# A change to a kernel

A Trainium2 kernel in raw Bass. Each change is traced through the code before it is run; then its result is given, and at the end why.

## The inputs

From the reference program:

~~~python
kernel_name = 'mk_perceiver_d2_seqx_r8_75a08e'
~~~

The reference program's inputs, by name, type and shape:

~~~text
x: float32 [8, 32, 256]
ctx_2048: float32 [8, 512, 256]
mask_BxS2_bk0: bool [8, 512]
L0_xattn_ln_w: float32 [256]
L0_xattn_ln_b: float32 [256]
L0_xattn_wq: float32 [2048, 256]
L0_xattn_wq_scale: float32 []
L0_xattn_q_in_scale: float32 [256]
L0_xattn_wqx: float32 [2048, 256]
L0_xattn_wqx_scale: float32 []
L0_xattn_qx_in_scale: float32 [256]
L0_xattn_wk: float32 [1024, 256]
L0_xattn_wk_scale: float32 []
L0_xattn_k_in_scale: float32 [256]
L0_xattn_wv: float32 [1024, 256]
L0_xattn_wv_scale: float32 []
L0_xattn_v_in_scale: float32 [256]
L0_xattn_w_kv_x: float32 [2048, 256]
L0_xattn_qln_w: float32 [128]
L0_xattn_qln_b: float32 [128]
L0_xattn_kln_w: float32 [128]
L0_xattn_kln_b: float32 [128]
L0_xattn_qxln_w: float32 [128]
L0_xattn_qxln_b: float32 [128]
L0_xattn_kxln_w: float32 [128]
L0_xattn_kxln_b: float32 [128]
L0_xattn_wproj: float32 [256, 4096]
L0_xattn_proj_w_scale: float32 []
L0_xattn_proj_in_scale: float32 []
L0_xattn_proj_smooth: float32 [4096]
L0_attn_Wxproj: float32 [129, 256]
L0_attn_Winproj: float32 [64, 256]
L0_attn_Woutproj: float32 [256, 64]
L0_attn_conv_w: float32 [256, 1, 4]
L0_attn_conv_b: float32 [256]
L0_attn_A_log: float32 [64]
L0_attn_D: float32 [256]
L0_ffn_Wr: float32 [256, 8]
L0_ffn_Wg: float32 [8, 256, 256]
L0_ffn_Wu: float32 [8, 256, 256]
L0_ffn_Wd: float32 [8, 256, 256]
L1_attn_Wq: float32 [256, 256]
L1_attn_Wk: float32 [256, 64]
L1_attn_Wv: float32 [256, 64]
L1_attn_Wo: float32 [256, 256]
L1_ffn_lut: float32 [16]
L1_ffn_gate_idx: int32 [688, 256]
L1_ffn_up_idx: int32 [688, 256]
L1_ffn_down_idx: int32 [256, 688]
~~~

## The kernel

This version passes the check below. Parts that the changes do not touch are left out, as marked.

~~~python
from contextlib import ExitStack
import concourse.bass as bass
from concourse import mybir
fp32 = mybir.dt.float32
fp32r = mybir.dt.float32r
bf16 = mybir.dt.bfloat16
u16 = mybir.dt.uint16
u8 = mybir.dt.uint8
i32 = mybir.dt.int32
ALU = mybir.AluOpType
ACT = mybir.ActivationFunctionType
AX = mybir.AxisListType.X
DS = bass.DynSlice
B, S, C, NK = 8, 32, 256, 512
T = B * S
TT, CT, KT = T // 128, C // 128, NK // 128
# ... lines 17 to 24 left out
INTER, IPAD = 688, 768
IT = IPAD // 128
LUTN = 16
NLUT = 3 * CT * IPAD
# ... lines 29 to 32 left out
for _name, _w in [("ln_w", CT), ("ln_b", CT), ("in_scale", 4 * CT), ("qln_w", 1), ("qln_b", 1), ("kln_w", 1),
                  ("kln_b", 1), ("qxln_w", 1), ("qxln_b", 1), ("kxln_w", 1), ("kxln_b", 1), ("smooth", 2 * NH),
                  ("conv_w", 4 * CT), ("conv_b", CT), ("ssm_d", CT), ("w_scale", 4), ("proj_w_scale", 1),
                  ("proj_in_scale", 1), ("lut", LUTN), ("a_log", 1)]:
    COL[_name] = slice(_n, _n + _w)
# ... lines 38 to 40 left out
for _name, _w in [("ident", 128), ("ones", 128), ("center", 128), ("mixed", S), ("cos", S), ("sin", S), ("iota", LUTN)]:
    CONST[_name] = slice(_n, _n + _w)
# ... lines 43 to 45 left out
WORDS = [
# ... lines 47 to 61 left out
    ("lutw", NLUT, LOOP, LATE, "xs"), ("luttmp", 3 * CT * IPAD, LOOP, LATE),
    ("idx", NLUT // 4, LOOP, LATE), ("low_bit", NLUT // 4, LOOP, LATE),
    ("keysT", CT * B * NK, TAIL, LATE), ("mask", 2 * TT * NK, TAIL, LATE),
    ("h", TT * C, TAIL, LATE), ("hT", CT * T, TAIL, LATE), ("maskraw", TT * NK // 4, TAIL, TAIL),
# ... lines 66 to 68 left out
    ("ffn", 2 * IT * T, LATE, LATE), ("rot", 2 * 512 + 2 * 2 * 128 + 2 * 256 + 2 * C, LATE, LATE),
# ... lines 70 to 96 left out
def build(nc, io, out):
    ctx = ExitStack()
    with ctx:
# ... lines 100 to 111 left out
        PS = ctx.enter_context(nc.psum_tensor("PS", [128, 4096], fp32))
# ... lines 113 to 127 left out
        def bank(n, *dims):
            v = PS[:, n * 512:(n + 1) * 512]
            if len(dims) == 2:
                return v[:, 0:dims[0] * dims[1]].rearrange("p (a b) -> p a b", a=dims[0])
            if len(dims) == 3:
                return v[:, 0:dims[0] * dims[1] * dims[2]].rearrange("p (a b c) -> p a b c", a=dims[0], b=dims[1])
            return v
# ... lines 135 to 155 left out
        lut_gap = small(LUTN // 2)
# ... lines 157 to 167 left out
        h, hT = buf("h", TT, C), buf("hT", CT, T)
# ... lines 169 to 199 left out
        lut_added = [sem("lut_added0"), sem("lut_added1"), sem("lut_added2")]
# ... lines 201 to 217 left out
        def stats(dve, step, n, srcs, k):
            for i, src in enumerate(srcs):
# ... lines 220 to 275 left out
        idx = buf("idx", 3, CT * IPAD, dtype=u8)
        lutt = buf("luttmp", 3, CT * IPAD)
        low_bit = buf("low_bit", 3, CT * IPAD, dtype=u8)
        idx_raw = buf("luttmp", 3, CT * IPAD, dtype=i32)
        lutw = buf("lutw", 3, CT * IPAD)
# ... lines 281 to 292 left out
        def keep_clock(n, nb):
            for _ in range(n):
                nc.tensor.matmul(bank(nb), busy[:, 0:128], busy, start=True, stop=True)
        def loop_pe(pe, turn, mix_core, scores_core):
# ... lines 297 to 380 left out
            def project_core(parts):
# ... lines 382 to 384 left out
                for part in parts:
                    pe.wait_ge(catc_ready, part + 1)
                    for i in range(4 * part, 4 * part + 4):
                        for j in range(TT):
                            last = nc.tensor.matmul(o[:, j, :], catc[:, i, j * 128:j * 128 + 128], wpc[:, i, :],
                                                    start=i == 0 and j == 0, stop=i == NH - 1, skip_group_check=True)
# ... lines 391 to 534 left out
        def leaf(act, k, m):
# ... lines 536 to 539 left out
            else:
                act.wait_ge(lut_added[m], 16 * (k - 1))
            nc.scalar.activation(lutt[:, m, :], low_bit[:, m, :], ACT.Identity, scale=lut_gap[:, k:k + 1],
                                 bias=col("lut", 2 * k)).then_inc(lut_leaf, 1)
        def term(dve, k, m):
            dve.wait_ge(lut_leaf, 3 * k + m + 1)
            nc.vector.scalar_tensor_tensor(lutt[:, m, :] if k else lutw[:, m, :], idx[:, m, :], float(2 * k),
                                           lutt[:, m, :], ALU.is_equal, ALU.mult).then_inc(lut_term, 1)
        def add_terms(pool, k):
            for m in range(3):
                pool.wait_ge(lut_term, 3 * k + m + 1)
                pool.dma_start(lutw[:, m, :], lutt[:, m, :], accum_op=ALU.add).then_inc(lut_added[m], 16)
# ... lines 552 to 566 left out
        def loop_dve(dve, self_step, quantize_core):
# ... lines 568 to 682 left out
            def quantize_values(p, hf):
                heads = slice(8 * hf, 8 * hf + 8)
# ... lines 685 to 732 left out
            quantize_heads(6, 4, slice(0, NH))
            dve.wait_ge(pctx, 16)
            for hf in range(2):
                heads = slice(8 * hf, 8 * hf + 8)
# ... lines 737 to 739 left out
            for hf in range(2):
                dve.wait_ge(v_full, 8 + hf)
                quantize_heads(7, 7 if hf else 3, slice(8 * hf, 8 * hf + 8))
# ... lines 743 to 747 left out
            nc.vector.memset(nt[:, 29:30], 0.0).then_inc(loop_over, 1)
        keysT_all, keys_all = buf("keysT", CT, B, NK), buf("keys", B, KT, C)
        o_ = [0]
        def ssm(*dims):
            n = 1
            for d in dims:
                n *= d
            view = buf("moe", *dims, skip=o_[0])
            o_[0] += n
            return view
        w_ssm, w_ssmo = buf("ssmw", CT, 4 * SSM), buf("ssmw", C, skip=4 * CT * SSM)[0:SSM, :]
        hpad, xc, diagD = buf("hpad", CT, B, S + 3), ssm(CT, T), ssm(CT, 128)
        sx, sy, sz, su, sa = (ssm(T)[0:SSM, :] for _ in range(5))
        wr = buf("ssmw", CT, NE, skip=4 * CT * SSM + C)
        assert o_[0] <= 2 * 2 * CT * T, o_
        wgu = [buf(name, 2, CT * C, skip=2 * k * CT * C) for name in ("gu_a", "gu_b") for k in range(2)]
        wdn = buf("down", NE, CT * C)
        wgu_lo = [buf(name, 2, CT * C, skip=2 * k * CT * C, dtype=fp32r) for name in ("gu_a", "gu_b") for k in range(2)]
        wgu_hi = [buf("gu_hi", 2, CT * C, skip=2 * k * CT * C, dtype=fp32r) for k in range(2)]
        hT_hi, hT_lo = buf("hT_hi", CT, T, dtype=fp32r), buf("hT_lo", CT, T, dtype=fp32r)
        hT_hi_ready, hT_split, gu_hi_ready, gu_split = (sem(n) for n in (
            "hT_hi_ready", "hT_split", "gu_hi_ready", "gu_split"))
        sg = [buf("moe", CT, T, skip=2 * k * CT * T) for k in range(2)]
        am = [buf("moe", CT, T, skip=(2 * k + 1) * CT * T) for k in range(2)]
        mask = buf("mask", TT, NK)
        negm = buf("mask", TT, NK, skip=TT * NK)
        mask_u8 = buf("maskraw", TT, NK, dtype=u8)
        mask_raw = buf("maskraw", TT, NK // 4, dtype=i32)
        pr = buf("probs", TT, NK)
        pT = buf("probs", TT, KT * 128, skip=TT * NK)
        r_ = [0]
        def rot(*dims):
            n = 1
            for d in dims:
                n *= d
            view = buf("rot", *dims, skip=r_[0])
            r_[0] += n
            return view
        wq_r, wk_r, wv_r, wo_r = rot(CT, 512), rot(2 * CT, 128), rot(CT, 256), rot(2, C)
        qr = buf("rotact", 4, T)
        kr, kt2 = buf("rotact", T, skip=2048), buf("rotact", T, skip=2304)
        vr = buf("rotact", TT, 256, skip=2560)
        rs_ = buf("probs", 32, 32)
        rp_ = buf("rotact", 32, 32, skip=3072)
        oT = buf("probs", 2, T, skip=1024)
        sgf, hm = buf("ffn", IT, T), buf("ffn", IT, T, skip=IT * T)
        ld_w = {n: sem("ld_" + n) for n in ("ssm", "keysT", "keys", "mask", "rot")}
        ld_e, ld_down = [sem(f"ld_experts{n}") for n in range(4)], sem("ld_down")
        x_ready, turned, hT_ready, diag_d, hpad_zero = (sem(n) for n in (
            "x_ready", "turned", "hT_ready", "diag_d", "hpad_zero"))
        ssm_p, conv_ready, ssm_x, soft_in, soft_out, decay, hm_ready, ssm_out_full = (sem(n) for n in (
            "ssm_p", "conv_ready", "ssm_x", "soft_in", "soft_out", "decay", "hm_ready", "ssm_out_full"))
        route_full, gap_ready, gap_exp, gu_full, silu_ready, act_ready, down_full, moe_added = (sem(n) for n in (
            "route_full", "gap_ready", "gap_exp", "gu_full", "silu_ready", "act_ready", "down_full", "moe_added"))
        mask_ready, sc_full, sc_shift, sc_exp, pt_full, pt_ready, read_full = (sem(n) for n in (
            "mask_ready", "sc_full", "sc_shift", "sc_exp", "pt_full", "pt_ready", "read_full"))
        qkv_full, rot_ready, v_ready, rsc_full, rsc_shift, rsc_exp, rp_ready, rmix_full, oT_ready, wo_full = (
            sem(n) for n in ("qkv_full", "rot_ready", "v_ready", "rsc_full", "rsc_shift", "rsc_exp", "rp_ready",
                             "rmix_full", "oT_ready", "wo_full"))
        ffn_full, ffn_silu, ffn_ready, ffn_out, stored = (sem(n) for n in (
            "ffn_full", "ffn_silu", "ffn_ready", "ffn_out", "stored"))
        oT_ready_act, pt_ready_act = sem("oT_ready_act"), sem("pt_ready_act")
        XC = {"proj": 1, "ssm": 3, "moe": 5, "read": 7, "rot": 9, "ffn": 11}
        ITEMS = [(e, (0, 1)) for e in range(NE - 2)] + [(e, (j,)) for j in range(TT) for e in (NE - 2, NE - 1)]
        def tokens(halves):
            return slice(128 * halves[0], 128 * halves[-1] + 128)
        def same_place(n):
# ... lines 815 to 825 stand in the diff
            sp.dma_start(w_ssm, io["ssm_in"]).then_inc(ld_w["ssm"], 16)
            sp.dma_start(w_ssmo, io["ssm_out"]).then_inc(ld_w["ssm"], 16)
            sp.dma_start(wr, io["router"]).then_inc(ld_w["ssm"], 16)
            sp.wait_ge(kx_full, 64)
            for e in range(4):
                sp.dma_start(wgu[e], io["gate_up"][e]).then_inc(ld_e[e], 16)
            sp.wait_ge(st_full, 32)
            sp.dma_start(wdn, io["down"]).then_inc(ld_down, 16)
            sp.wait_ge(loop_over, 3)
            for j in range(TT):
                for b4 in range(4):
                    sp.dma_start(mask_raw[32 * b4:32 * b4 + 32, j, :],
                                 io["mask"][4 * j + b4:4 * j + b4 + 1, :].broadcast_to([32, NK // 4])).then_inc(ld_w["mask"], 16)
            sp.wait_ge(proj_out, 2)
            for b in range(B):
                sp.dma_start(keysT_all[:, :, b, :], io["ctxT"][b]).then_inc(ld_w["keysT"], 16)
            for b in range(4):
                sp.dma_start(keys_all[:, b, :, :], io["ctx"][b]).then_inc(ld_w["keys"], 16)
            for e in range(4, NE):
                sp.wait_ge(gu_full, 2 * (e - 4) + 2)
                sp.dma_start(wgu[e - 4], io["gate_up"][e]).then_inc(ld_e[e - 4], 16)
                sp.dma_start(keys_all[:, e, :, :], io["ctx"][e]).then_inc(ld_w["keys"], 16)
            sp.wait_ge(x_ready, XC["moe"] + 1)
            sp.dma_start(wq_r, io["wq_rot"]).then_inc(ld_w["rot"], 16)
            sp.dma_start(wk_r.rearrange("p (a c) n -> p a c n", a=2), io["wk_rot"]).then_inc(ld_w["rot"], 16)
            sp.dma_start(wv_r, io["wv_rot"]).then_inc(ld_w["rot"], 16)
            sp.dma_start(wo_r, io["wo_rot"]).then_inc(ld_w["rot"], 16)
            for j in range(TT):
                sp.wait_ge(x_ready, XC["ffn"] + j)
                sp.dma_start(out[:, j, :], x[:, j, :]).then_inc(stored, 16)
            sp.wait_ge(stored, 16 * TT)
        def tail_pe(pe):
            def turn_half(k, j):
                pe.wait_ge(ln_done, 2 * k + j)
                for c in range(CT):
                    last = nc.tensor.transpose(bank(TURNED[k, j], CT, 128)[:, c, :], h[:, j, c * 128:c * 128 + 128], ident)
                last.then_inc(turned, 1)
            def ssm_inputs(j):
                pe.wait_ge(hT_ready, 1 + j)
                for i in (2, 0, 1):
                    o = bank(SSM_IN[j][i // 2])[0:SSM, (i % 2) * 128:(i % 2) * 128 + 128]
                    for c in range(CT):
                        last = nc.tensor.matmul(o, w_ssm[:, c, i * SSM:(i + 1) * SSM],
                                                hpad[:, c, 4 * j:4 * j + 4, 3:S + 3], start=c == 0, stop=c == CT - 1)
                    if i != 0:
                        last.then_inc(ssm_p, 1)
            def ssm_states(j):
                t = slice(128 * j, 128 * j + 128)
                pe.wait_ge(conv_ready, 1 + j)
                for c in range(CT):
                    last = nc.tensor.matmul(bank(SSM_X[j])[0:SSM, 0:128], w_ssm[:, c, 3 * SSM:4 * SSM], xc[:, c, t],
                                            start=c == 0, stop=c == CT - 1)
                last.then_inc(ssm_x, 1)
                for c in range(CT):
                    nc.tensor.matmul(bank(SSM_OUT[j])[:, c * 128:c * 128 + 128], xc[:, c, t], diagD[:, c, :],
                                     start=c == 0, stop=False, skip_group_check=True)
            def ssm_outputs(j):
                pe.wait_ge(hm_ready, 1 + j)
                nc.tensor.matmul(bank(SSM_OUT[j])[:, 0:C], sz[:, j * 128:j * 128 + 128], w_ssmo, start=False, stop=True,
                                 skip_group_check=True).then_inc(ssm_out_full, 1)
            def route(j):
                pe.wait_ge(hT_ready, 3 + j)
                for c in range(CT):
                    last = nc.tensor.matmul(bank(5, TT, NE)[:, j, :], hT[:, c, j * 128:j * 128 + 128], wr[:, c, :],
                                            start=c == 0, stop=c == CT - 1)
                last.then_inc(route_full, 1)
            keep_clock(4, 2)
            turn_half(1, 0)
# ... lines 894 to 896 left out
            keep_clock(3, 4)
            turn_half(1, 1)
# ... lines 899 to 902 left out
            keep_clock(4, 4)
            ssm_outputs(1)
            keep_clock(6, 4)
            turn_half(2, 0)
            turn_half(2, 1)
            route(0)
            route(1)
            def gate_up(n):
# ... lines 911 to 919 left out
                for i in range(2):
                    o = bank(gate_bank(n) + i, CT, T)
                    for m in range(CT):
                        for c in range(CT):
                            w = slice(c * C + m * 128, c * C + m * 128 + 128)
                            if not split:
                                last = nc.tensor.matmul(o[:, m, t], wgu[e % 4][:, i, w], hT[:, c, t], start=c == 0,
# ... lines 927 to 960 left out
            def read_scores(j):
                pe.wait_ge(hT_ready, 5 + j)
                for c in range(CT):
                    for b in range(4 * j, 4 * j + 4):
                        q0 = 32 * (b % 4)
                        last = nc.tensor.matmul(bank(SCORED[j])[q0:q0 + 32, :], hT[:, c, b * S:b * S + S], keysT_all[:, c, b, :],
                                                start=c == 0, stop=c == CT - 1, skip_group_check=True)
# ... lines 968 to 973 left out
            def read_mix(j):
                pe.wait_ge(pt_ready_act, j + 1)
                for t in range(KT):
                    for b in range(4 * j, 4 * j + 4):
                        q0 = 32 * (b % 4)
                        last = nc.tensor.matmul(bank(READ[j])[q0:q0 + 32, 0:C], pT[:, j, t * 128 + q0:t * 128 + q0 + 32],
                                                keys_all[:, b, t, :], start=t == 0, stop=t == KT - 1,
                                                skip_group_check=True)
                last.then_inc(read_full, 1)
            turn_half(3, 0)
            pe.wait_ge(ld_w["keysT"], 16 * B)
            read_scores(0)
            turn_half(3, 1)
            read_scores(1)
            turn_probs(0)
            pe.wait_ge(ld_w["keys"], 16 * B)
            pe.wait_ge(moe_added, 11)
            read_mix(0)
            turn_probs(1)
            read_mix(1)
            def rotary_inputs(j):
                t = slice(128 * j, 128 * j + 128)
                pe.wait_ge(hT_ready, 7 + j)
                for a in range(2):
                    for c in range(CT):
                        last = nc.tensor.matmul(bank(KEYED[j], 4, 128)[:, a, :], wk_r[:, a * CT + c, :], hT[:, c, t],
                                                start=c == 0, stop=c == CT - 1)
                last.then_inc(qkv_full, 1)
                for a in range(4):
                    for c in range(CT):
                        last = nc.tensor.matmul(bank(ASKED[j], 4, 128)[:, a, :], wq_r[:, c, a * 128:(a + 1) * 128],
                                                hT[:, c, t], start=c == 0, stop=c == CT - 1)
                last.then_inc(qkv_full, 1)
                for c in range(CT):
                    last = nc.tensor.matmul(bank(VALUED[j])[:, 0:256], hT[:, c, t], wv_r[:, c, :],
                                            start=c == 0, stop=c == CT - 1)
                last.then_inc(qkv_full, 1)
            def rotary_scores(j):
                pe.wait_ge(rot_ready, j + 1)
                if j:
                    pe.wait_ge(rsc_shift, 1)
                for g in range(4):
                    for b in range(4 * j, 4 * j + 4):
                        q0 = 32 * (b % 4)
                        last = nc.tensor.matmul(bank(4 + g)[q0:q0 + 32, 0:128],
                                                kr[32 * g:32 * g + 32, b * S:b * S + S],
                                                qr[32 * g:32 * g + 32, :, b * S:b * S + S], start=True, stop=True)
                last.then_inc(rsc_full, 1)
            def rotary_mix(j):
                rpv = rs_.rearrange("p (j g h a) q -> p g j a h q", g=4, j=TT, h=2)
                pe.wait_ge(v_ready, TT)
                pe.wait_ge(rp_ready, j + 1)
                for b4 in range(4):
                    q0 = 32 * b4
                    for g in range(4):
                        for a in range(2):
                            last = nc.tensor.matmul(bank(MIXED[j][b4])[32 * g:32 * g + 32, 0:64],
                                                    vr[q0:q0 + 32, j, 128 * a + 32 * g:128 * a + 32 * g + 32],
                                                    rpv[q0:q0 + 32, g, j, a], start=a == 0, stop=a == 1)
                last.then_inc(rmix_full, 1)
            def rotary_out(j):
                pe.wait_ge(oT_ready_act, j + 1)
                for h2 in range(2):
                    last = nc.tensor.matmul(bank(PROJECTED[j])[:, 0:C], oT[:, h2, j * 128:j * 128 + 128], wo_r[:, h2, :],
                                            start=h2 == 0, stop=h2 == 1)
                last.then_inc(wo_full, 1)
            turn_half(4, 0)
            pe.wait_ge(sc_shift, 2)
            pe.wait_ge(ld_w["rot"], 64)
            rotary_inputs(0)
            turn_half(4, 1)
# ... lines 1045 to 1085 stand in the diff
                last = nc.scalar.activation(diagD[:, c, :], ident, ACT.Copy, scale=col("ssm_d", c))
            last.then_inc(diag_d, 1)
            def half_rstd(k, j):
                act.wait_ge(ln_var, 2 * k + 6 + j)
                step(nc.scalar.activation(rs0[:, j:j + 1], mv[:, j, 1:2], ACT.Ln, bias=eps))
                nc.scalar.activation(rs0[:, j:j + 1], rs0[:, j:j + 1], ACT.Exp, scale=-0.5).then_inc(ln_rstd, 1)
            def pad_half(j):
                act.wait_ge(turned, 1 + j)
                act.wait_ge(hpad_zero, 1)
                nc.scalar.activation(hpad[:, :, 4 * j:4 * j + 4, 3:S + 3],
                                     bank(TURNED[1, j], CT, 4, S), ACT.Copy).then_inc(hT_ready, 1)
            def softplus(j):
                t = slice(128 * j, 128 * j + 128)
                act.wait_ge(ssm_p, 2 * j + 1)
                step(nc.scalar.activation(sy[:, t], bank(SSM_IN[j][1])[0:SSM, 0:128], ACT.Abs))
                step(nc.scalar.activation(sy[:, t], sy[:, t], ACT.Exp, scale=-1.0))
                nc.scalar.activation(sy[:, t], sy[:, t], ACT.Ln, bias=ones[0:SSM, 0:1]).then_inc(soft_out, 1)
            def decays(j):
                t = slice(128 * j, 128 * j + 128)
                act.wait_ge(soft_in, 1 + j)
                nc.scalar.activation(sa[:, t], sx[:, t], ACT.Exp, scale=negA[0:SSM, :]).then_inc(decay, 1)
            step(nc.scalar.activation(negA[0:SSM, :], col("a_log")[0:SSM, :], ACT.Exp))
            step(nc.scalar.activation(negA[0:SSM, :], negA[0:SSM, :], ACT.Copy, scale=-1.0))
            half_rstd(1, 0)
            pad_half(0)
            half_rstd(1, 1)
            softplus(0)
            decays(0)
            pad_half(1)
            softplus(1)
            decays(1)
            def hi_of_experts(e):
                act.wait_ge(ld_e[e % 4], 16 * (e // 4 + 1))
                if e > 1:
                    act.wait_ge(gu_full, 2 * e - 2)
                nc.scalar.activation(wgu_hi[e % 2], wgu[e % 4], ACT.Copy).then_inc(gu_hi_ready, 1)
            half_rstd(2, 0)
            hi_of_experts(0)
            half_rstd(2, 1)
            hi_of_experts(1)
            act.wait_ge(hT_ready, 4)
            nc.scalar.activation(hT_hi, hT, ACT.Copy).then_inc(hT_hi_ready, 1)
            act.wait_ge(gap_ready, 1)
            nc.scalar.activation(gate2[:, 0, :], gate2[:, 1, :], ACT.Exp).then_inc(gap_exp, 1)
            def silu(n):
                k, t = n % 2, tokens(ITEMS[n][1])
                act.wait_ge(gu_full, 2 * n + 1)
                if n > 1:
                    act.wait_ge(act_ready, same_place(n) + 1)
                nc.scalar.activation(sg[k][:, :, t], bank(gate_bank(n), CT, T)[:, :, t], ACT.Silu).then_inc(silu_ready, 1)
            nc.scalar.preload_act_table(ACT.Silu)
            for n in range(len(ITEMS)):
                silu(n)
                if n + 2 < NE - 2:
                    hi_of_experts(n + 2)
                if 1 <= n <= 3:
                    leaf(act, LUTN // 2 - 1, n - 1)
            nc.scalar.preload_act_table_set("natural_log_exp_and_others")
            def read_exponentials(j):
                act.wait_ge(sc_shift, j + 1)
                nc.scalar.activation(pr[:, j, :], pr[:, j, :], ACT.Exp, bias=amax[:, j:j + 1],
                                     accum_out=asum[:, j:j + 1]).then_inc(sc_exp, 1)
            def copy_probs(j):
                act.wait_ge(pt_full, j + 1)
                nc.scalar.activation(pT[:, j, :], bank(PROBED[j]), ACT.Copy).then_inc(pt_ready_act, 1)
            def copy_values(j):
                act.wait_ge(qkv_full, 3 * j + 3)
                nc.scalar.activation(vr[:, j, :], bank(VALUED[j])[:, 0:256], ACT.Copy).then_inc(v_ready, 1)
            def rotary_exponentials(j):
                act.wait_ge(rsc_shift, j + 1)
                r = rs_[:, 16 * j:16 * j + 16, :]
                nc.scalar.activation(r, r, ACT.Exp, scale=0.25).then_inc(rsc_exp, 1)
            def turn_heads(j):
                act.wait_ge(rmix_full, j + 1)
                for b4 in range(4):
                    last = nc.scalar.copy(oT[:, :, 128 * j + 32 * b4:128 * j + 32 * b4 + 32], bank(MIXED[j][b4], 8, 2, S)[:, 0])
                last.then_inc(oT_ready_act, 1)
            half_rstd(3, 0)
            half_rstd(3, 1)
            read_exponentials(0)
            copy_probs(0)
            read_exponentials(1)
            copy_probs(1)
            half_rstd(4, 0)
            half_rstd(4, 1)
# ... lines 1171 to 1188 stand in the diff
            pool.wait_ge(proj_out, 2)
            pool.wait_ge(gu_full, 3)
            step(nc.gpsimd.tensor_copy(mask, mask_u8))
            nc.gpsimd.tensor_scalar(negm, mask, -1.0, 1e30, ALU.add, ALU.mult).then_inc(mask_ready, 1)
            add_terms(pool, LUT_STEPS + 1)
        def tail_dve(dve, step):
            def half_stats(k, j):
                dve.wait_ge(x_ready, 2 * k - 1 + j)
                step(nc.vector.bn_stats(st[:, j, :], x[:, j, :]))
                nc.vector.bn_aggr(mv[:, j, :], st[:, j, :]).then_inc(ln_var, 1)
                dve.wait_ge(ln_var, 2 * k + 6 + j)
                step(nc.vector.tensor_scalar(var[:, j:j + 1], mv[:, j, 1:2], EPS, None, ALU.add))
            def half_normal(k, j):
                dve.wait_ge(ln_rstd, 2 * k + 6 + j)
                newton(dve, step, rs[:, j:j + 1], rs0[:, j:j + 1], var[:, j:j + 1], nt[:, j:j + 1])
                nc.vector.tensor_scalar(h[:, j, :], x[:, j, :], mv[:, j, 0:1], rs[:, j:j + 1], ALU.subtract, ALU.mult)\
                    .then_inc(ln_done, 1)
            def read_half(k, j):
                dve.wait_ge(turned, 2 * k - 1 + j)
                nc.vector.tensor_copy(hT[:, :, 128 * j:128 * j + 128], bank(TURNED[k, j], CT, 128)).then_inc(hT_ready, 1)
            nc.vector.memset(hpad[:, :, :, 0:3], 0.0).then_inc(hpad_zero, 1)
            xcv = xc.rearrange("p c (b s) -> p c b s", b=B)
            def convolve(j):
                b = slice(4 * j, 4 * j + 4)
                dve.wait_ge(hT_ready, 1 + j)
                for c in range(CT):
                    last = nc.vector.tensor_scalar(xcv[:, c, b], hpad[:, c, b, 0:S], col("conv_w", 4 * c), col("conv_b", c),
                                                   ALU.mult, ALU.add)
                step(last)
                for k in range(1, 4):
                    for c in range(CT):
                        last = nc.vector.scalar_tensor_tensor(xcv[:, c, b], hpad[:, c, b, k:S + k],
                                                              col("conv_w", 4 * c + k), xcv[:, c, b], ALU.mult, ALU.add)
                    if k < 3:
                        step(last)
                last.then_inc(conv_ready, 1)
            def step_sizes(j):
                t = slice(128 * j, 128 * j + 128)
                dve.wait_ge(soft_out, 1 + j)
                nc.vector.scalar_tensor_tensor(sx[:, t], bank(SSM_IN[j][1])[0:SSM, 0:128], 0.0, sy[:, t], ALU.max, ALU.add)\
                    .then_inc(soft_in, 1)
            def scan(j):
                t = slice(128 * j, 128 * j + 128)
                dve.wait_ge(soft_in, 1 + j)
                dve.wait_ge(ssm_p, 2 * j + 2)
                step(nc.vector.tensor_tensor(su[:, t], sx[:, t], bank(SSM_IN[j][0])[0:SSM, 0:128], ALU.mult))
                dve.wait_ge(ssm_x, 1 + j)
                step(nc.vector.tensor_tensor(su[:, t], su[:, t], bank(SSM_X[j])[0:SSM, 0:128], ALU.mult))
                dve.wait_ge(decay, 1 + j)
                step(nc.vector.memset(sa[:, t].rearrange("p (b s) -> p b s", b=4)[:, :, 0:1], 0.0))
                step(nc.vector.tensor_tensor_scan(sy[:, t], sa[:, t], su[:, t], 0.0, ALU.mult, ALU.add))
                nc.vector.tensor_tensor(sz[:, t], sy[:, t], bank(SSM_IN[j][0])[0:SSM, 128:256], ALU.mult).then_inc(hm_ready, 1)
            def add_ssm(j):
                dve.wait_ge(ssm_out_full, 1 + j)
                nc.vector.tensor_tensor(x[:, j, :], x[:, j, :], bank(SSM_OUT[j])[:, 0:C], ALU.add).then_inc(x_ready, 1)
            dve.wait_ge(loop_over, 3)
            half_stats(1, 0)
            half_normal(1, 0)
            dve.wait_ge(proj_out, 2)
            nc.vector.scalar_tensor_tensor(x[:, 1, :], bank(1)[:, 0:C], pscale, x[:, 1, :], ALU.mult, ALU.add)\
                .then_inc(x_ready, 1)
            half_stats(1, 1)
            convolve(0)
            half_normal(1, 1)
            step_sizes(0)
            scan(0)
            convolve(1)
# ... lines 1256 to 1270 left out
            nc.vector.tensor_tensor(hT_lo, hT, hT_hi, ALU.subtract).then_inc(hT_split, 1)
# ... lines 1272 to 1339 left out
            dve.wait_ge(moe_added, 11)
            nc.vector.memset(nt[:, 29:30], 0.0).then_inc(x_ready, 1)
            read_half(3, 0)
            half_stats(3, 1)
            half_normal(3, 1)
            def masked_scores(j):
                dve.wait_ge(sc_full, j + 1)
                step(nc.vector.scalar_tensor_tensor(pr[:, j, :], bank(SCORED[j]), C ** -0.5, negm[:, j, :], ALU.mult, ALU.add))
            def read_maxima(j):
                nc.vector.tensor_reduce(amax[:, j:j + 1], pr[:, j, :], AX, ALU.max, negate=True).then_inc(sc_shift, 1)
            def read_weights(j):
                dve.wait_ge(sc_exp, j + 1)
                step(nc.vector.reciprocal(asum[:, j:j + 1], asum[:, j:j + 1]))
                step(nc.vector.tensor_tensor(asum[:, j:j + 1], asum[:, j:j + 1], attends[:, j:j + 1], ALU.mult))
            def add_read(j):
                dve.wait_ge(read_full, j + 1)
                nc.vector.scalar_tensor_tensor(x[:, j, :], bank(READ[j])[:, 0:C], asum[:, j:j + 1], x[:, j, :],
                                               ALU.mult, ALU.add).then_inc(x_ready, 1)
            masked_scores(0)
            read_half(3, 1)
            read_maxima(0)
            masked_scores(1)
            read_maxima(1)
            read_weights(0)
            add_read(0)
            half_stats(4, 0)
            read_weights(1)
            half_normal(4, 0)
            read_half(4, 0)
            add_read(1)
            half_stats(4, 1)
            half_normal(4, 1)
            def rotate_keys(j):
                t = slice(128 * j, 128 * j + 128)
                dve.wait_ge(qkv_full, 3 * j + 1)
                k1, k2 = (v[:, t].rearrange("p (b s) -> p b s", b=4) for v in (kr, kt2))
                o1, o2 = (bank(KEYED[j], 4, 4, S)[:, a] for a in range(2))
                cos, sin = (const(name).unsqueeze(1).broadcast_to([128, 4, S]) for name in ("cos", "sin"))
                nc.vector.tensor_tensor(k1, o1, cos, ALU.mult)
                step(nc.vector.tensor_tensor(k2, o2, sin, ALU.mult))
                nc.vector.tensor_tensor(kr[:, t], kr[:, t], kt2[:, t], ALU.add)
            def rotate_queries(j):
                t = slice(128 * j, 128 * j + 128)
                mixed = const("mixed").unsqueeze(1).broadcast_to([128, 4, S])
                dve.wait_ge(qkv_full, 3 * j + 2)
                for a in range(4):
                    last = nc.vector.tensor_tensor(qr[:, a, t].rearrange("p (b s) -> p b s", b=4),
                                                   bank(ASKED[j], 4, 4, S)[:, a], mixed, ALU.mult)
                last.then_inc(rot_ready, 1)
            def rotary_shift(j):
                m = slice(16 * j, 16 * j + 16)
                dve.wait_ge(rsc_full, j + 1)
                src = PS[:, 2048:4096].rearrange("p (g q) -> p g q", g=4)[:, :, 0:128]
                step(nc.vector.transpose(rs_[:, m, :].rearrange("p (g a) q -> p g (a q)", g=4), src))
                step(nc.vector.tensor_reduce(amax[:, m], rs_[:, m, :], AX, ALU.max))
                nc.vector.tensor_tensor(rs_[:, m, :], rs_[:, m, :], amax[:, m].unsqueeze(2).broadcast_to([128, 16, 32]),
                                        ALU.subtract).then_inc(rsc_shift, 1)
            def rotary_sums(j):
                m = slice(16 * j, 16 * j + 16)
                dve.wait_ge(rsc_exp, j + 1)
                step(nc.vector.tensor_reduce(asum[:, m], rs_[:, m, :], AX, ALU.add))
                step(nc.vector.reciprocal(asum[:, m], asum[:, m]))
            def rotary_weights(j):
                m = slice(16 * j, 16 * j + 16)
                step(nc.vector.tensor_tensor(rp_[:, m, :], rs_[:, m, :], asum[:, m].unsqueeze(2)
                                             .broadcast_to([128, 16, 32]), ALU.mult))
                nc.vector.transpose(rs_[:, m, :], rp_[:, m, :]).then_inc(rp_ready, 1)
# ... lines 1407 to 1419 stand in the diff
            half_stats(5, 0)
            rotary_sums(1)
            half_normal(5, 0)
            rotary_weights(1)
# ... lines 1424 to 1439 stand in the diff
        block = ctx.enter_context(nc.Block())
        @block.sync
        def _(sp):
            sp.dma_start(x, io["x"]).then_inc(ld_x, 16)
            sp.dma_start(vec, io["vectors"]).then_inc(ld_const, 16)
            sp.dma_start(consts, io["consts"]).then_inc(ld_const, 16)
            sp.dma_start(wch[0], io["chunks"][0]).then_inc(ld_chunk[0], 16)
            sp.dma_start(wkn, io["wk_nat"]).then_inc(ld_wkn, 16)
            sp.dma_start(wkT, io["wkT"]).then_inc(ld_wkT, 16)
            sp.dma_start(wch[1], io["chunks"][1]).then_inc(ld_chunk[1], 16)
            for n in range(2, NCH):
                sp.wait_ge(proj_full, 4 * (n - 1))
                sp.dma_start(wch[n % 2], io["chunks"][n]).then_inc(ld_chunk[n % 2], 16)
                if n == 3:
                    for b in range(2):
                        sp.dma_start(ctxT[b], io["ctxT"][b]).then_inc(ld_ctxT[b], 16)
                        sp.dma_start(keysr[b], io["ctx"][b]).then_inc(ld_ctx[b], 16)
                    sp.dma_start(wvT, io["wvT"]).then_inc(ld_wvT, 16)
            sp.wait_ge(ring_full, RING_AT["scores3"] + 1)
            sp.dma_start(wpc, io["wproj"][:, 0:NH, :]).then_inc(ld_wpc, 16)
            sp.wait_ge(ring_full, RING_AT["mix4"] + 4)
            for m in range(3):
                sp.dma_start(idx_raw[:, m, :], io["idx"][:, m, :]).then_inc(ld_idx[m], 16)
            def load_ctxT(b, k):
                sp.wait_ge(st_full, 4 * b - 4)
                sp.dma_start(ctxT[k], io["ctxT"][DS(b, 1)].rearrange("o p c n -> (o p) c n")).then_inc(ld_ctxT[k], 16)
            def load_ctx(b, k):
                sp.wait_ge(pctx, 2 * b - 2)
                sp.dma_start(keysr[k], io["ctx"][DS(b, 1)].rearrange("o p c n -> (o p) c n")).then_inc(ld_ctx[k], 16)
            load_ctxT(2, 0)
            load_ctxT(3, 1)
            for i in range(1, 3):
                load_ctx(2 * i, 0)
                load_ctxT(2 * i + 2, 0)
                load_ctx(2 * i + 1, 1)
                load_ctxT(2 * i + 3, 1)
                if i == 1:
                    sp.dma_start(wpx, io["wproj"][:, NH:2 * NH, :]).then_inc(ld_wpx, 16)
            load_ctx(6, 0)
            load_ctx(7, 1)
            tail_sync(sp)
        @block.tensor
        def _(pe):
            def ring(name, i=0):
                u = RING_AT[name] + i
                if u >= 4:
                    who = RING_OWNER[u - 4]
                    pe.wait_ge(ring_read[who], reads(who, u - 3))
                return 4 + u % 4
            pe.wait_ge(ld_const, 32)
            keep_clock(14, 0)
            pe.wait_ge(ln_done, 1)
            o = bank(ring("lnT"), CT, T)
            for i in range(4):
                j, c = i // CT, i % CT
                last = nc.tensor.transpose(o[:, c, j * 128:j * 128 + 128], raw[0][:, j, c * 128:c * 128 + 128], ident)
            last.then_inc(ring_full, 4)
            keep_clock(5, 0)
            def project(n):
                pe.wait_ge(xs_ready, SCALED.index(VARIANT[n]) + 1)
                pe.wait_ge(ld_chunk[n % 2], 16 * (n // 2 + 1))
                for q in range(4):
                    j, hf = q // 2, q % 2
                    if n:
                        pe.wait_ge(proj_read, 4 * n - 3 + q)
                    for c in range(CT):
                        last = nc.tensor.matmul(bank(q), xs[:, VARIANT[n], c, j * 128:j * 128 + 128],
# ... lines 1507 to 1583 left out
        def _(act):
            step = Steps(act, act_step)
            nc.scalar.preload_act_table_set("natural_log_exp_and_others")
# ... lines 1587 to 1803 left out
def kernel(**inputs):
# ... lines 1805 to 1822 left out
    cols += [np.broadcast_to(a["L1_ffn_lut"].reshape(1, LUTN), (128, LUTN))]
# ... lines 1824 to 1832 left out
    consts = np.ascontiguousarray(np.concatenate([
        np.eye(128), np.ones((128, 128)), np.eye(128) - 1.0 / D, mixed, cos, sin,
        np.broadcast_to(np.arange(LUTN)[None, :], (128, LUTN))], 1).astype(f32))
# ... lines 1836 to 1848 left out
    pad = np.full((C, IPAD - INTER), LUTN, np.int32)
# ... lines 1850 to 1852 left out
    idx = np.stack([tiles(t).reshape(128, CT * IPAD) for t in idx], 1)
# ... lines 1854 to 1881 left out
~~~

## The check

Each version is built for the chip and then run in the instruction-level simulator with its race detector on. The run must end, and the outputs must be finite and agree with the reference within bounds. A version can fail by a data race, a semaphore race, a deadlock, NaN or inf, wrong values, a read of memory that it has not written, or a refusal by the build. The simulator fills memory that was never written with NaN and refuses most reads of bytes that still belong to an earlier tile.

## Change 1, to the kernel above

~~~diff
--- before.py
+++ after.py
@@ -815,11 +815,11 @@
             return n - 2 if n < 8 else n - 4
         def gate_bank(n):
             return {8: 6, 9: 0}.get(n, 2 * (n % 2))
-        TURNED = {(1, 0): 5, (1, 1): 6, (2, 0): 2, (2, 1): 7, (3, 0): 2, (3, 1): 3, (4, 0): 4, (4, 1): 5, (5, 0): 1, (5, 1): 5}
+        TURNED = {(1, 0): 5, (1, 1): 6, (2, 0): 2, (2, 1): 7, (3, 0): 2, (3, 1): 3, (4, 0): 4, (4, 1): 5, (5, 0): 1, (5, 1): 1}
         SSM_IN, SSM_X, SSM_OUT = ((2, 3), (7, 0)), (4, 1), (5, 6)
         SCORED, PROBED, READ, KEYED, ASKED, VALUED = (6, 7), (0, 1), (2, 3), (6, 1), (7, 2), (0, 3)
         MIXED, PROJECTED = ((0, 1, 2, 3), (4, 5, 6, 7)), (0, 4)
-        HIDDEN, SUMMED = ((2, 3, 6, 7), (0, 1, 4, 5)), (2, 3)
+        HIDDEN, SUMMED = ((2, 3, 6, 7), (0, 4, 2, 3)), (5, 6)
         FFN_PARTS = ((0, 4), (4, 6))
         def tail_sync(sp):
             sp.wait_ge(st_full, 28)
@@ -1045,41 +1045,50 @@
             rotary_scores(0)
             rotary_inputs(1)
             rotary_scores(1)
-            keep_clock(7, 1)
             rotary_mix(0)
+            keep_clock(2, 1)
             rotary_out(0)
-            keep_clock(7, 2)
+            keep_clock(8, 2)
+            turn_half(5, 0)
+            def ffn_in(j, p, m):
+                t = slice(128 * j, 128 * j + 128)
+                i0, i1 = FFN_PARTS[p]
+                o = bank(HIDDEN[j][2 * p + m], 4, 128)
+                for i in range(i0, i1):
+                    for c in range(CT):
+                        w0 = c * IPAD + i * 128
+                        last = nc.tensor.matmul(o[:, i - i0, :], lutw[:, m, w0:w0 + 128], hT[:, c, t],
+                                                start=c == 0, stop=c == CT - 1)
+                last.then_inc(ffn_full, 1)
+            def ffn_down(j, p):
+                i0, i1 = FFN_PARTS[p]
+                pe.wait_ge(ffn_ready, 2 * j + p + 1)
+                for i in range(i0, i1):
+                    last = nc.tensor.matmul(bank(SUMMED[j])[:, 0:C], hm[:, i, j * 128:j * 128 + 128],
+                                            lutw[:, 2, i * C:(i + 1) * C], start=i == 0, stop=i == IT - 1,
+                                            skip_group_check=True)
+                if p == 1:
+                    last.then_inc(ffn_out, 1)
             rotary_mix(1)
-            def ffn_in(j):
-                t = slice(128 * j, 128 * j + 128)
-                pe.wait_ge(hT_ready, 9 + j)
-                for p, (i0, i1) in enumerate(FFN_PARTS):
-                    for m in range(2):
-                        o = bank(HIDDEN[j][2 * p + m], 4, 128)
-                        for i in range(i0, i1):
-                            for c in range(CT):
-                                w0 = c * IPAD + i * 128
-                                last = nc.tensor.matmul(o[:, i - i0, :], lutw[:, m, w0:w0 + 128], hT[:, c, t],
-                                                        start=c == 0, stop=c == CT - 1)
-                        last.then_inc(ffn_full, 1)
-            def ffn_down(j):
-                for i in range(IT):
-                    if i in (0, 4):
-                        pe.wait_ge(ffn_ready, 2 * j + i // 4 + 1)
-                    last = nc.tensor.matmul(bank(SUMMED[j])[:, 0:C], hm[:, i, j * 128:j * 128 + 128],
-                                            lutw[:, 2, i * C:(i + 1) * C], start=i == 0, stop=i == IT - 1)
-                last.then_inc(ffn_out, 1)
-            turn_half(5, 0)
-            rotary_out(1)
-            pe.wait_ge(rsc_shift, 2)
             for m in range(2):
                 pe.wait_ge(lut_added[m], 16 * (LUTN // 2 - 1))
-            ffn_in(0)
+            pe.wait_ge(hT_ready, 9)
+            ffn_in(0, 0, 0)
+            rotary_out(1)
+            ffn_in(0, 0, 1)
+            ffn_in(0, 1, 0)
+            ffn_in(0, 1, 1)
+            pe.wait_ge(lut_added[2], 16 * (LUTN // 2 - 1))
+            ffn_down(0, 0)
             turn_half(5, 1)
-            ffn_in(1)
-            pe.wait_ge(lut_added[2], 16 * (LUTN // 2 - 1))
-            ffn_down(0)
-            ffn_down(1)
+            ffn_down(0, 1)
+            pe.wait_ge(hT_ready, 10)
+            ffn_in(1, 0, 0)
+            ffn_in(1, 0, 1)
+            ffn_in(1, 1, 0)
+            ffn_in(1, 1, 1)
+            ffn_down(1, 0)
+            ffn_down(1, 1)
         def tail_act(act, step):
             act.wait_ge(loop_over, 3)
             for c in range(CT):
@@ -1171,18 +1180,24 @@
             copy_values(0)
             rotary_exponentials(0)
             copy_values(1)
+            turn_heads(0)
             rotary_exponentials(1)
-            turn_heads(0)
             half_rstd(5, 0)
             turn_heads(1)
+            def ffn_silus(j, p):
+                t = slice(128 * j, 128 * j + 128)
+                i0, i1 = FFN_PARTS[p]
+                act.wait_ge(ffn_full, 4 * j + 2 * p + 1)
+                nc.scalar.activation(sgf[:, i0:i1, t], bank(HIDDEN[j][2 * p], 4, 128)[:, 0:i1 - i0, :], ACT.Silu)\
+                    .then_inc(ffn_silu, 1)
+            nc.scalar.preload_act_table(ACT.Silu)
+            ffn_silus(0, 0)
+            nc.scalar.preload_act_table_set("natural_log_exp_and_others")
             half_rstd(5, 1)
             nc.scalar.preload_act_table(ACT.Silu)
-            for j in range(TT):
-                t = slice(128 * j, 128 * j + 128)
-                for p, (i0, i1) in enumerate(FFN_PARTS):
-                    act.wait_ge(ffn_full, 4 * j + 2 * p + 1)
-                    nc.scalar.activation(sgf[:, i0:i1, t], bank(HIDDEN[j][2 * p], 4, 128)[:, 0:i1 - i0, :], ACT.Silu)\
-                        .then_inc(ffn_silu, 1)
+            ffn_silus(0, 1)
+            ffn_silus(1, 0)
+            ffn_silus(1, 1)
         def tail_pool(pool, step):
             add_terms(pool, LUT_STEPS)
             pool.wait_ge(ld_w["mask"], 16 * B)
@@ -1407,13 +1422,21 @@
             def add_rotary(j):
                 dve.wait_ge(wo_full, j + 1)
                 nc.vector.tensor_tensor(x[:, j, :], x[:, j, :], bank(PROJECTED[j])[:, 0:C], ALU.add).then_inc(x_ready, 1)
+            def ffn_products(j, p):
+                t = slice(128 * j, 128 * j + 128)
+                i0, i1 = FFN_PARTS[p]
+                dve.wait_ge(ffn_silu, 2 * j + p + 1)
+                dve.wait_ge(ffn_full, 4 * j + 2 * p + 2)
+                nc.vector.tensor_tensor(hm[:, i0:i1, t], sgf[:, i0:i1, t],
+                                        bank(HIDDEN[j][2 * p + 1], 4, 128)[:, 0:i1 - i0, :], ALU.mult)\
+                    .then_inc(ffn_ready, 1)
             rotate_keys(0)
             read_half(4, 1)
             rotate_queries(0)
             rotary_shift(0)
             rotate_keys(1)
+            rotary_sums(0)
             rotate_queries(1)
-            rotary_sums(0)
             rotary_weights(0)
             rotary_shift(1)
             add_rotary(0)
@@ -1424,16 +1447,12 @@
             read_half(5, 0)
             add_rotary(1)
             half_stats(5, 1)
+            ffn_products(0, 0)
             half_normal(5, 1)
             read_half(5, 1)
-            for j in range(TT):
-                t = slice(128 * j, 128 * j + 128)
-                for p, (i0, i1) in enumerate(FFN_PARTS):
-                    dve.wait_ge(ffn_silu, 2 * j + p + 1)
-                    dve.wait_ge(ffn_full, 4 * j + 2 * p + 2)
-                    nc.vector.tensor_tensor(hm[:, i0:i1, t], sgf[:, i0:i1, t],
-                                            bank(HIDDEN[j][2 * p + 1], 4, 128)[:, 0:i1 - i0, :], ALU.mult)\
-                        .then_inc(ffn_ready, 1)
+            ffn_products(0, 1)
+            ffn_products(1, 0)
+            ffn_products(1, 1)
             for j in range(TT):
                 dve.wait_ge(ffn_out, j + 1)
                 nc.vector.tensor_tensor(x[:, j, :], x[:, j, :], bank(SUMMED[j])[:, 0:C], ALU.add).then_inc(x_ready, 1)
~~~

### Trace

1. Hunks in order.
 - `TURNED[5,1]` goes from bank 5 to 1. `HIDDEN[1]` goes from (0,1,4,5) to (0,4,2,3). `SUMMED` goes from (2,3) to (5,6).
 - PE tail: `keep_clock(7, 1)` before `rotary_mix(0)` goes and `keep_clock(2, 1)` comes after it. `keep_clock(7, 2)` becomes `keep_clock(8, 2)`. `turn_half(5, 0)` moves before `rotary_mix(1)`. `ffn_in` and `ffn_down` are split by part and interleaved. `pe.wait_ge(rsc_shift, 2)` is removed.
 - ACT: `turn_heads(0)` moves before `rotary_exponentials(1)`. `ffn_silus(0, 0)` moves before `half_rstd(5, 1)`, with table preloads around it.
 - DVE: `rotary_sums(0)` moves before `rotate_queries(1)`. `ffn_products(0, 0)` moves before `half_normal(5, 1)`.

2. PE up to the first mix. `rotary_scores(1)` waits `rot_ready` 2 and `rsc_shift` 1, then writes banks 4 to 7, columns 0:128, and raises `rsc_full` to 2. `rotary_mix(0)` waits `v_ready` 2 and `rp_ready` 1, then writes banks 0,1,2,3, columns 0:64. Their former readers are `copy_values(0)` on bank 0, `rotate_keys(1)` on bank 1, `rotate_queries(1)` on bank 2 and `copy_values(1)` on bank 3. `v_ready` 2 covers the ACT reads and `rot_ready` 2 covers the DVE reads. The mix itself is safe.

3. Next on PE is `keep_clock(2, 1)`: `nc.tensor.matmul(bank(nb), busy[:, 0:128], busy, start=True, stop=True)` with nb = 1. The output is `PS[:, 512:1024]`, all of bank 1 on 128 partitions. What does bank 1 hold then? `MIXED[0] = (0, 1, 2, 3)`, so `MIXED[0][1]` is bank 1 and holds the mix for b4 = 1. Its reader is ACT's `turn_heads(0)`: `act.wait_ge(rmix_full, j + 1)`, then `nc.scalar.copy(oT[...], bank(MIXED[j][b4], 8, 2, S)[:, 0])`, columns 0:64.

4. Is there a wait between the last mix matmul and the two `keep_clock` matmuls? `last.then_inc(rmix_full, 1)` ends the mix, and `keep_clock` contains no wait. The first PE wait after that is `pe.wait_ge(oT_ready_act, j + 1)` inside `rotary_out(0)`, which comes after `keep_clock`. So the ACT read of bank 1 and the PE overwrite have no order between them. ACT must first see the semaphore and copy b4 = 0, while PE goes straight on. In the old text the filler came before the mix, so this pair did not exist. The Trainium skill's PSUM page says TensorE writing and ScalarE reading one bank and quadrant together is a collision. Here the very bytes overlap as well.

5. Could `turn_heads(0)` always come first? It starts only after `rmix_full` 1, which the matmul directly before `keep_clock` raises. Nothing holds PE, so no edge exists on any schedule.

6. Next `rotary_out(0)` writes bank 4 (`PROJECTED[0]`), columns 0:256, after `oT_ready_act` 1. Bank 4 holds g = 0 of `rotary_scores(1)`, read by DVE in `rotary_shift(1)` through `PS[:, 2048:4096]`. What orders the read before the write? Formerly ACT ran `rotary_exponentials(1)`, which waits `rsc_shift` 2, before `turn_heads(0)`, so `oT_ready_act` 1 implied the shift. Now `turn_heads(0)` needs only `rmix_full` 1, that is `rp_ready` 1. DVE raises that in `rotary_weights(0)`, before `rotary_shift(1)`. The edge is lost, making a second race on bank 4.

7. `keep_clock(8, 2)` follows `oT_ready_act` 1, so bank 2 has been read. `turn_half(5, 0)` writes bank 1 after `ln_done` 10, which `half_normal(5, 0)` raises. That is in order.

8. `rotary_mix(1)` writes banks 4 to 7 after `rp_ready` 2. DVE's `rotary_shift(1)` and `add_rotary(0)` both precede `rotary_weights(1)`, which closes the removed `rsc_shift` wait here.

9. Cycle check. DVE `rotary_sums(0)` needs `rsc_exp` 1, from ACT after `rsc_shift` 1, which is already raised. ACT `turn_heads(0)` needs `rmix_full` 1: PE needs `rot_ready` 2 from `rotate_queries(1)` and `rp_ready` 1, both before `rotary_shift(1)`. `half_normal(5, 0)` needs `half_rstd(5, 0)`, which sits behind `rotary_exponentials(1)`, and that needs `rsc_shift` 2. No loop is found.

10. FFN half 0. `ffn_in(0,0,0)` writes bank 2 and `rotary_out(1)` writes bank 4 after `oT_ready_act` 2. Banks 3, 6 and 7 follow; `turn_heads(1)` has by then read 6 and 7. `ffn_down(0,0)` writes bank 5 after `ffn_ready` 1. `ffn_products(0, 0)` needs `ffn_silu` 1 and `ffn_full` 2; ACT issues that silu before `half_rstd(5, 1)`. `turn_half(5, 1)` writes bank 1, which `hT_ready` 9 shows was read. `ffn_down(0,1)` needs `ffn_ready` 2, behind `read_half(5, 1)` and `turned` 10, which PE has issued. This section is ordered.

11. FFN half 1. Bank 0 is old `MIXED[0]`, already read. Bank 4 was read by `add_rotary(1)`, before `ffn_ready` 1. Banks 2 and 3 were read before `ffn_ready` 1. `SUMMED[1]` is bank 6, whose silu reader finished before `ffn_ready` 2. Counts: `ffn_full` reaches 8 and waits go to 1,2,3,4,5,6,7,8; `ffn_ready` reaches 4. All agree.

12. Weighing. The bank 1 overwrite by `keep_clock(2, 1)` is unordered against `turn_heads(0)` on every schedule and is met first. The bank 4 pair (`rotary_out(0)` against `rotary_shift(1)`) comes next. Wrong values could follow too, but the detector should report the unordered access earlier. The forecast is a data race on PSUM.

Verdict before the run: it fails with a data race (chance of passing: 3 in 100).

### Result

The version failed with a data race.

~~~text
PsumBankConflict: PSUM bank conflict (core 0): Activation READ(PS) and the earlier PE WRITE(PS) both use PSUM bank 1, partitions 0-31, and nothing orders them: the earlier instruction is PE instruction #1612 and engine Activation is only synchronized with PE instructions through #1610.
Prior Instruction I-2049 :  PE Matmult out=[dt.float32@PS_set+512:[[4096, 128], [1, 512]]] in=[dt.bfloat16@consts_dt.float32_set:[[992, 128], [1, 512]], dt.bfloat16@consts_dt.float32_set:[[992, 128], [1, 128]]] start_tensor_calc=True stop_tensor_calc=True tile_size=(128, 128) tile_position=(0, 0) 
Current Instruction I-3102 : ACT TensorCopy out=[dt.float32@probs_dt.float32_set+1056:[[2048, 128], [256, 2], [1, 32]]] in=[dt.float32@PS_set+512:[[4096, 128], [1, 64]]] 
~~~

## Trying a fix

Steps 3 to 5 found it. PE #1612 at `PS+512`, 512 columns wide, is the second matmul of `keep_clock(2, 1)`; #1610 ends `rotary_mix(0)`. Activation's bank 1 read, 64 columns, is `turn_heads(0)`. All eight banks are then live, so the filler must precede the mix.

~~~diff
--- before.py
+++ after.py
@@ -1046,6 +1046,6 @@
             rotary_inputs(1)
             rotary_scores(1)
+            keep_clock(2, 1)
             rotary_mix(0)
-            keep_clock(2, 1)
             rotary_out(0)
             keep_clock(8, 2)
~~~

Before the mix, bank 1 is free: `rotary_scores(1)` waited for `rot_ready` 2, after `rotate_keys(1)` read it. Step 6's suspected bank 4 race needs no cure: `PROJECTED` is (0, 4), so `rotary_out(0)` writes bank 0 after `oT_ready_act` 1. Banks 4 to 7 wait for `rp_ready` 2. Counts are unchanged. A hidden fault in the reordered FFN or in left-out buffer placement remains the risk, but passing is likelier. Chance of passing: 91 in 100.

The patched version passed the check.

The run confirms in the simulator that moving the filler cures the fault, and that the bank 4 race suspected in step 6 needed no cure; it was not run on a chip. No order is added. Given up is the filler between the mix and `rotary_out(0)`. The cause's "must precede the mix" is false: behind `rotary_out(0)`'s wait for `oT_ready_act` 1, bank 1 is free too, so the filler could join `keep_clock(8, 2)` there.

## Why change 1 failed

Accesses by TensorE and another engine to the same PSUM bank and partitions need an order between them, and a TensorE write that replaces a result has to come after the other engine's read of that result. The first half comes from the message ("nothing orders them"), the second from the data that the read needs. Before the change, `keep_clock(7, 1)` preceded the mix, and `keep_clock(7, 2)` followed `rotary_out(0)`'s wait. By the Trainium skill's PSUM page, such accesses collide on a chip when they overlap in time. Even without overlap, a filler landing before the read would replace the mix result, so the fault is one that a chip can meet (not run).

The trace in hindsight. The forecast of a data race was right. Steps 3 to 5 decided it.

Step 6 is false: "`rotary_out(0)` writes bank 4 (`PROJECTED[0]`)". The code has `PROJECTED` = `(0, 4)`, so it writes bank 0, which `turn_heads(0)` has read before `oT_ready_act` 1. There is no second race, and the patched version passes without a wait for `rsc_shift` 2 there. Step 12 repeats it with "The bank 4 pair".

Step 11 is false on "Bank 0 is old `MIXED[0]`, already read": its last content is `rotary_out(0)`'s output. `add_rotary(0)` reads that ahead of `ffn_products(0, 0)` on DVE, so `ffn_ready` 1 covers it.

The pass of the patched version supports, in the simulator, the ordering found in steps 8 to 11, with the reader of bank 0 corrected as above.

To carry over. When clock-keeping filler matmuls are moved in a raw kernel, check which result their bank holds at the new place and whether PE has waited for its reader; look up each bank in its table by the right index.
